# A change to a kernel

A Trainium2 kernel in Tile. Each change is traced through the code before it is run; then its result is given, and at the end why.

## The inputs

The reference program's inputs, by name, type and shape:

~~~text
x: float32 [3125, 256]
src: int32 [50000]
dst: int32 [50000]
edge_attr_128: float32 [50000, 128]
edge_attr_16: float32 [50000, 16]
edge_attr_64: float32 [50000, 64]
edge_weight1: float32 [50000, 1]
L0_gnn_W_in2f: float32 [256, 256]
L0_gnn_Wf1: float32 [64, 256]
L0_gnn_bf1: float32 [256]
L0_gnn_Wf2: float32 [256, 256]
L0_gnn_bf2: float32 [256]
L0_gnn_Wo1: float32 [256, 256]
L0_gnn_bo1: float32 [256]
L0_gnn_Wo2: float32 [256, 256]
L0_gnn_bo2: float32 [256]
L0_ffn_router_w: float32 [8, 256]
L0_ffn_w1: float32 [8, 256, 256]
L0_ffn_b1: float32 [8, 256]
L0_ffn_w2: float32 [8, 256, 256]
L0_ffn_b2: float32 [8, 256]
L1_gnn_W_l: float32 [256, 256]
L1_gnn_b_l: float32 [256]
L1_gnn_W_r: float32 [256, 256]
L1_gnn_b_r: float32 [256]
L1_gnn_W_e: float32 [16, 256]
L1_gnn_att: float32 [4, 64]
L1_gnn_W_res: float32 [256, 256]
L1_gnn_bias: float32 [256]
L1_ffn_Wg: float32 [256, 8]
L1_ffn_bg: float32 [8]
L1_ffn_W1: float32 [8, 256, 1024]
L1_ffn_b1: float32 [8, 1024]
L1_ffn_W2: float32 [8, 1024, 256]
L1_ffn_b2: float32 [8, 256]
L2_gnn_W1: float32 [256, 128]
L2_gnn_b1: float32 [128]
L2_gnn_W2: float32 [128, 64]
L2_gnn_b2: float32 [64]
L2_gnn_W3: float32 [64, 128]
L2_gnn_b3: float32 [128]
L2_gnn_W4: float32 [128, 256]
L2_gnn_b4: float32 [256]
L2_ffn_Wr: float32 [256, 8]
L2_ffn_br: float32 [8]
L2_ffn_W1: float32 [8, 256, 256]
L2_ffn_b1: float32 [8, 256]
L2_ffn_g1: float32 [8, 256]
L2_ffn_be1: float32 [8, 256]
L2_ffn_m1: float32 [8, 256]
L2_ffn_v1: float32 [8, 256]
L2_ffn_W2: float32 [8, 256, 256]
L2_ffn_b2: float32 [8, 256]
L2_ffn_g2: float32 [8, 256]
L2_ffn_be2: float32 [8, 256]
L2_ffn_m2: float32 [8, 256]
L2_ffn_v2: float32 [8, 256]
L2_ffn_Wo: float32 [8, 256, 256]
L2_ffn_bo: float32 [8, 256]
L3_gnn_Wn: float32 [256, 256]
L3_gnn_bn: float32 [256]
L3_gnn_We: float32 [256, 128]
L3_gnn_be: float32 [256]
L3_gnn_attn: float32 [1, 1, 256]
L3_ffn_gate_w: float32 [256, 8]
L3_ffn_gate_b: float32 [8]
L3_ffn_w1: float32 [8, 256, 1024]
L3_ffn_b1: float32 [8, 1024]
L3_ffn_w2: float32 [8, 1024, 256]
L3_ffn_b2: float32 [8, 256]
~~~

## The kernel

This version passes the check below. Parts that the changes do not touch are left out, as marked.

~~~python
import math
from contextlib import ExitStack
import concourse.bass as bass
import concourse.tile as tile
from concourse import mybir
from concourse.masks import make_identity, make_upper_triangular
from concourse._compat import with_exitstack
F32 = mybir.dt.float32
I32 = mybir.dt.int32
BF16 = mybir.dt.bfloat16
U8 = mybir.dt.uint8
FP8 = mybir.dt.float8e4
AF = mybir.ActivationFunctionType
OP = mybir.AluOpType
AX = mybir.AxisListType
PSUM = bass.MemoryType.PSUM
DRAM = bass.MemoryType.DRAM
# ... lines 18 to 20 left out
P = 128
N = 3125
D = 256
KD = D // P
NT = 25
NP = NT * P
E = 50000
EC = (E + P - 1) // P
EL = E - (P - 1) * EC
PR = 2 * P
NPAIR = (E + NT * (PR - 1)) // PR
NB = 2 * NPAIR
NB2 = NB
# ... lines 34 to 40 stand in the diff
B_EA, B_ONE, B_T, B_AT, B_FROM, BW = 0, 16, 17, 18, 19, 32
NEXP = 8
ST = 256
NS = (2 * N + NEXP * (ST - 1)) // ST
DS = 4
NDS = (NT + DS - 1) // DS
NFIX = NT * NDS
NMORE = (E - 1) // P
# ... lines 49 to 51 left out
GROUP_BOUND = "a node tile's index is a sum of at most 24 comparisons"
BLOCKS = [(t, min(4, NT - t)) for t in range(0, NT, 4)]
CAP = math.ceil(1.25 * N / NEXP)
CROWS = (CAP + 15) // 16 * 16
# ... lines 56 to 60 left out
def repeat(ap, n):
    return ap.rearrange("p (o m) -> p o m", o=1).to_broadcast([ap.shape[0], n, ap.shape[1]])
# ... lines 63 to 73 left out
def load_edges(c, t, src, c0=0, n=EC, fill=0.0):
# ... lines 75 to 77 left out
    def rows(p0, p1, dims):
        return bass.AP(tensor=src.tensor, offset=src.offset + (p0 * EC + c0) * d, ap=[[EC * d, p1 - p0]] + dims)
    m = min(n, EL - c0)
    if m == n:
        nc.sync.dma_start(t[:, :n], rows(0, P, dims))
        return
    nc.vector.memset(t[96:, :n], fill)
    for p0, p1 in ((0, 112), (112, P - 1)):
        nc.sync.dma_start(t[p0:p1, :n], rows(p0, p1, dims))
    if m > 0:
        dims[0][1] = m
        nc.sync.dma_start(t[P - 1 :, :m], rows(P - 1, P, dims))
# ... lines 90 to 100 left out
def load_cols(c, pool, ps, src, name):
# ... lines 102 to 104 left out
    rows = pool.tile([m, P], F32, name=name + "_r")
    nc.sync.dma_start(rows, flat.rearrange("(m p) -> m p", p=P))
    pt = ps.tile([P, m], F32, name="pcols")
    nc.tensor.transpose(pt, rows, c.ident[:m, :m])
# ... lines 109 to 111 left out
def layernorm(c, residual, ys=None):
    nc, tc = c.nc, c.tc
    with tc.tile_pool(name="ln", bufs=3) as wp, tc.tile_pool(name="ln1", bufs=1) as w1, tc.tile_pool(
        name="lnps", bufs=3, space=PSUM
    ) as pp:
        mv = w1.tile([P, NT, 2], F32, name="mv")
        for t in range(NT):
            st = wp.tile([P, 6], F32, name="st")
            nc.vector.bn_stats(st, c.x[:, t, :])
            nc.vector.bn_aggr(mv[:, t, :], st)
        rstd = w1.tile([P, NT], F32, name="rstd")
        root = nc.scalar.activation(rstd, mv[:, :, 1], AF.Sqrt, bias=c.eps[:, 0:1])
        nc.vector.reciprocal(rstd, rstd)
        for t in range(NT):
            y = wp.tile([P, D], F32, name="y") if ys is None else ys[:, t, :]
            nc.vector.tensor_scalar(
                y, c.x[:, t, :], mv[:, t, 0:1], rstd[:, t : t + 1], op0=OP.subtract, op1=OP.mult
            )
            pt = pp.tile([P, KD, P], F32, name="pt")
            for k in range(KD):
                nc.tensor.transpose(pt[:, k, :], y[:, k * P : (k + 1) * P], c.ident)
            nc.scalar.copy(c.yT[:, :, t * P : (t + 1) * P], pt)
            if residual:
                nc.vector.tensor_add(c.x[:, t, :], c.x[:, t, :], y)
    return root
def dense(c, ps, t, w, brow=None):
    nc = c.nc
    for k in range(KD):
        nc.tensor.matmul(
            ps, c.yT[:, k, t * P : (t + 1) * P], w[:, k, :], start=(k == 0),
            stop=(k == KD - 1 and brow is None),
        )
    if brow is not None:
# ... lines 145 to 154 left out
def groups_of(c, grp, b, n, engine, top=NT - 1):
# ... lines 156 to 160 left out
def at(ap, reg):
    return ap[:, bass.ds(reg, 1), :].rearrange("p a d -> p (a d)")
def gather(c, out, table, idx):
    return c.nc.gpsimd.indirect_dma_start(
        out=out, out_offset=None, in_=table, in_offset=bass.IndirectOffsetOnAxis(ap=idx, axis=0)
    )
def one_hot(c, out, to):
    c.nc.vector.tensor_scalar(out, c.iota, to, None, op0=OP.is_equal)
def edge_ends(c, keep, wp, key, name, parts):
    nc = c.nc
    ki = wp.tile([P, EC], I32, name="ki")
    load_edges(c, ki, key, fill=NP)
    ti = wp.tile([P, EC], I32, name="ti")
    gf, of, lf = (
# ... lines 175 to 180 left out
    nc.vector.tensor_copy(of, ki)
    return gf, of, lf
def constants(c, cp):
    nc = c.nc
    def iota(shape, pattern, base, cm, name):
        t = cp.tile(shape, F32, name=name)
        nc.gpsimd.iota(t, pattern=pattern, base=base, channel_multiplier=cm, allow_small_or_imprecise_dtypes=True)
        return t
    c.tri = cp.tile([P, P], F32, name="tri")
    make_upper_triangular(nc, c.tri, val=1.0, diag=False)
    c.trib = cp.tile([P, P], BF16, name="trib")
    nc.vector.tensor_copy(c.trib, c.tri)
# ... lines 193 to 198 stand in the diff
    nc = c.nc
    c.pairs = cp.tile([P, NPAIR], F32, name="pairs")
    nc.gpsimd.iota(c.pairs, pattern=[[1, NPAIR]], base=0, channel_multiplier=0, allow_small_or_imprecise_dtypes=True)
    c.one = cp.tile([P, EC], F32, name="one")
    nc.vector.memset(c.one, 1.0)
def edge_places(c, cp, wp, pp, gf, posi, grp, lasts=None, gra=None):
    nc = c.nc
    cnt = cp.tile([P, NT], F32, name="cnt")
    for g in range(NT):
        m = wp.tile([P, EC], F32, name="m")
        nc.vector.tensor_scalar(m, gf, float(g), None, op0=OP.is_equal)
        nc.vector.tensor_reduce(cnt[:, g : g + 1], m, AX.X, OP.add)
        yield
    pre = pp.tile([P, 2, NT], F32, name="pre", bufs=1)
    nc.tensor.matmul(pre[:, 0, :], c.tri, cnt, start=True, stop=True)
    nc.tensor.matmul(pre[:, 1, :], c.ones, cnt, start=True, stop=True)
    ni = cp.tile([P, NT], I32, name="ni")
    nf = cp.tile([P, NT], F32, name="nf")
    nc.vector.tensor_scalar_add(ni, pre[:, 1, :], float(PR - 1))
# ... lines 218 to 222 left out
    if lasts is not None:
# ... lines 224 to 228 left out
    nc.vector.scalar_tensor_tensor(off, first, float(PR), pre[:, 0, :], op0=OP.mult, op1=OP.add)
# ... lines 230 to 233 left out
    for g in range(NT):
        m = wp.tile([P, EC], F32, name="m")
        nc.vector.tensor_scalar(m, gf, float(g), None, op0=OP.is_equal)
# ... lines 237 to 241 left out
    ti = wp.tile([P, EC], I32, name="ti")
    ki = wp.tile([P, EC], I32, name="ki")
# ... lines 244 to 249 left out
    nc.vector.scalar_tensor_tensor(pos, pos, float(NB), a, op0=OP.mult, op1=OP.add)
    r = wp.tile([P, EC], F32, name="r")
    m = wp.tile([P, EC], F32, name="m")
    nc.vector.tensor_tensor_scan(r, one, one, float(NB * P - 1), op0=OP.mult, op1=OP.add)
    nc.vector.tensor_scalar(m, gf, float(NT), None, op0=OP.is_ge)
# ... lines 255 to 266 left out
    if gra is not None:
        nc.vector.tensor_copy(gra.rearrange("p (q i) -> p q i", i=2), bcast(gr, 2))
def put_counts(c, n, after):
    b = c.cdone
    c.cdone = min(b + n, NB)
    if c.cdone > b:
        cs = slice(b, c.cdone)
        with c.tc.issue_after(after.ins):
            put_records(c, c.rec_c, c.crec[:, cs, :], c.cpos[:, cs], "adjacency")
def put_records(c, rec, rc, posi, group):
    nc, tc = c.nc, c.tc
    for j in range(posi.shape[1]):
        st = nc.gpsimd.indirect_dma_start(
            out=rec, out_offset=bass.IndirectOffsetOnAxis(ap=posi[:, j : j + 1], axis=0),
            in_=rc[:, j, :], in_offset=None,
        )
        tc.declare_no_dep(st.ins, group=group, reason="rows of other edges")
        tc.add_to_no_dep_group(group, st.ins)
    return st
# ... lines 286 to 334 left out
def l0_gnn(c, I):
    nc, tc = c.nc, c.tc
    with tc.tile_pool(name="l0", bufs=1) as cp:
# ... lines 338 to 344 left out
        with tc.tile_pool(name="l0c", bufs=2, space=PSUM) as pp:
            bf1 = load_cols(c, cp, pp, I["L0_gnn_bf1"], "bf1")
            bo1 = load_cols(c, cp, pp, I["L0_gnn_bo1"], "bo1")
        with tc.tile_pool(name="l0e", bufs=1) as ep:
            last = l0_messages(c, I, ep, w_in, wf1, bf1, wf2, bf2)
        with tc.tile_pool(name="l0s", bufs=1) as ap, tc.tile_pool(name="l0w", bufs=2) as wp:
# ... lines 351 to 354 left out
            rows = c.rec_a[: NB * P, :].rearrange("(p t) w -> p t w", p=P)
            per = RB_FIRST // (NB // TB2)
            with tc.tile_pool(name="l0ps", bufs=4, space=PSUM) as pp:
# ... lines 358 to 373 left out
            with tc.tile_pool(name="l0ps2", bufs=2, space=PSUM) as pp:
# ... lines 375 to 396 left out
def l0_messages(c, I, ep, w_in, wf1, bf1, wf2, bf2):
    nc, tc = c.nc, c.tc
    zero = ep.tile([P, AW], F32, name="zmsg")
    nc.gpsimd.memset(zero, 0.0)
    nc.gpsimd.memset(zero[:, D : D + 1], -1.0)
    rows = c.rec_a[: NB * P, :].rearrange("(p t) w -> p t w", p=P)
# ... lines 403 to 408 left out
    with tc.tile_pool(name="l0x", bufs=2) as wp, tc.tile_pool(name="l0d", bufs=1) as dp, tc.tile_pool(
        name="l0dw", bufs=1
    ) as dw, tc.tile_pool(name="l0p", bufs=2, space=PSUM) as pp:
# ... lines 412 to 416 left out
        t0 = E // PR * 2
# ... lines 418 to 436 left out
        with tc.tile_pool(name="l0y", bufs=1) as yp, tc.tile_pool(name="l0yw", bufs=2) as yw:
            c.yT = yp.tile([P, KD, NP], F32, name="yT")
            root = layernorm(c, residual=True)
            with tc.tile_pool(name="l0q", bufs=1, space=PSUM) as qp:
# ... lines 441 to 447 left out
        tc.add_manual_dep(
            both.ins, root.ins.name,
            mybir.DependencyInfo(mybir.DependencyClass.NoSync, mybir.DependencyReason.DATA),
            reason="the square roots have another set",
        )
        with tc.tile_pool(name="l0g", bufs=4) as gp, tc.tile_pool(name="l0dp", bufs=1, space=PSUM) as qp:
# ... lines 454 to 465 left out
            with tc.issue_after(both.ins):
# ... lines 467 to 471 left out
                for b in range(0, EC, TB2):
# ... lines 473 to 496 left out
                    last = put_records(c, c.rec_a, g[:, :n, :], posi[:, b : b + n], "by src")
# ... lines 498 to 500 left out
def logits_of(c, cp, w, brow, name):
    nc, tc = c.nc, c.tc
    lg = cp.tile([P, NT, NEXP], F32, name=name)
    with tc.tile_pool(name=name + "ps", bufs=1, space=PSUM) as pp:
# ... lines 505 to 531 left out
def one_hot8(c, cp, xf, r, name):
    nc = c.nc
    oh = cp.tile([P, NT, NEXP], F32, name=name)
    nc.vector.tensor_tensor(
        oh, repeat(c.iota[:, :NEXP], NT), xf[:, :, r : r + 1].to_broadcast([P, NT, NEXP]), OP.is_equal
    )
    return oh
def add_biases(c, comb, b, name):
    nc, tc = c.nc, c.tc
    with tc.tile_pool(name=name, bufs=2) as wp, tc.tile_pool(name=name + "ps", bufs=2, space=PSUM) as pp:
# ... lines 542 to 551 left out
def hidden(c, pp, hT, w, inT, n, m, act, bufs=3):
# ... lines 553 to 558 left out
def expert_out(c, pp, hT, w, t0, nt, comb, e):
    nc = c.nc
    kc = w.shape[1]
    for j in range(nt):
# ... lines 563 to 565 left out
        xt = c.x[:, t0 + j, :]
        nc.vector.scalar_tensor_tensor(xt, po, comb[:, t0 + j, e : e + 1], xt, op0=OP.mult, op1=OP.add)
def route(c, cp, xf):
# ... lines 569 to 577 left out
    with tc.tile_pool(name="rtps", bufs=1, space=PSUM) as pp:
# ... lines 579 to 586 left out
        run = cp.tile([P, NEXP, NT], F32, name="rrun")
# ... lines 588 to 591 left out
    ni = cp.tile([P, NEXP], I32, name="rni")
    nf = cp.tile([P, NEXP], F32, name="rnf")
    nc.vector.tensor_scalar_add(ni, run[:, :, NT - 1], float(ST - 1))
    nc.vector.tensor_single_scalar(ni, ni, ST.bit_length() - 1, op=OP.logical_shift_right)
# ... lines 596 to 599 left out
    bi = c.supers
    ex = cp.tile([1, NS], F32, name="rex")
    nc.vector.memset(ex, 0.0)
    for e in range(1, NEXP):
        nc.vector.scalar_tensor_tensor(ex, bi, first[0:1, e : e + 1], ex, op0=OP.is_ge, op1=OP.add)
    exi = cp.tile([1, NS], I32, name="rexi")
    nc.vector.tensor_copy(exi, ex)
    base = cp.tile([P, NEXP], F32, name="rbase")
    nc.vector.tensor_scalar(base, first, float(ST), -1.0, op0=OP.mult, op1=OP.add)
# ... lines 609 to 611 left out
    spare = c.rspare
    rows, to = [], []
    for r in range(2):
# ... lines 615 to 618 left out
        ri = cp.tile([P, NT], I32, name=f"rri{r}")
        nc.vector.tensor_copy(ri, row)
        last = cp.tile([P, 1], F32, name=f"rlast{r}")
        sp = spare[:, r : r + 1]
        nc.vector.tensor_sub(last, row[:, NT - 1 :], sp)
        nc.vector.scalar_tensor_tensor(last, last, real, sp, op0=OP.mult, op1=OP.add)
        ti = cp.tile([P, NT], I32, name=f"rti{r}")
        nc.vector.tensor_copy(ti, ri)
        nc.vector.tensor_copy(ti[:, NT - 1 :], last)
# ... lines 628 to 649 stand in the diff
        with tc.tile_pool(name="moe", bufs=2) as wp, tc.tile_pool(name="moeps", bufs=2, space=PSUM) as pp:
            side = beside(wp, pp) if beside else iter(())
            for b in range(NS):
                (es,) = groups_of(c, exi, b, 1, SPE, NEXP - 1)
                (ev,) = groups_of(c, exi, b, 1, DVE, NEXP - 1)
                wa = wp.tile([P, KD, hid], F32, name="ew1")
                wb = wp.tile([P, mc, D], F32, name="ew2")
                b2 = wp.tile([P, D], F32, name="eb2")
                nc.sync.dma_start(
                    wa, I[w1n][bass.ds(es, 1)].rearrange("o (c p) n -> p (o c) n", p=P)
                )
                nc.sync.dma_start(
                    wb, I[w2n][bass.ds(es, 1)].rearrange("o (c p) n -> p (o c) n", p=P)
                )
                nc.sync.dma_start(b2, I[b2n][bass.ds(es, 1)].to_broadcast([P, D]))
# ... lines 665 to 674 stand in the diff
                    nc.vector.tensor_copy(bT[:, :, s * P : (s + 1) * P], pt)
                hT = wp.tile([P, mc, ST], F32, name="hT")
                for m in range(mc):
                    hidden(
                        c, pp, hT, wa, bT, ST, m,
                        lambda o, i, m=m, bc=bc: nc.scalar.activation(o, i, AF.Gelu, bias=bc[:, m : m + 1]),
                        bufs=2,
                    )
                    next(side, None)
                for s in range(SR):
                    po = pp.tile([P, D], F32, name="po", bufs=2)
                    for m in range(mc):
                        nc.tensor.matmul(po, hT[:, m, s * P : (s + 1) * P], wb[:, m, :], start=(m == 0), stop=(m == mc - 1))
                        if m % 2:
                            next(side, None)
# ... lines 690 to 699 stand in the diff
                    v = wp.tile([P, D], F32, name="vr")
                    last = gather(c, v, c.obuf, ri[:, t : t + 1])
                    xt = c.x[:, t, :]
                    nc.vector.scalar_tensor_tensor(xt, v, w[:, t : t + 1], xt, op0=OP.mult, op1=OP.add)
    return last
def adjacency_places(c, cp):
    nc, tc = c.nc, c.tc
    W = DS * P
    row = lambda name, dt=F32: cp.tile([P, NB], dt, name=name)
    at_, to = c.ends[:, :, 0], c.ends[:, :, 1]
    ti, si = row("ai", I32), row("asi", I32)
    S, dl, valid = row("aS"), row("adl"), row("avalid")
    nc.vector.tensor_copy(ti, to)
# ... lines 713 to 718 left out
    nc.vector.tensor_scalar(c.crec[:, :, 1], dl, float(-W // 2), None, op0=OP.add)
    u = row("au")
    nc.vector.tensor_scalar(u, c.gra, float(NT), None, op0=OP.mult)
    nc.vector.scalar_tensor_tensor(c.crec[:, :, 2], S, float(DS), u, op0=OP.mult, op1=OP.add)
    nc.vector.memset(c.crec[:, :, 3], 0.0)
    same, last, one = row("asame"), row("alast"), row("aone")
# ... lines 725 to 727 left out
    nc.vector.memset(last[:, NB - 1 :], 1.0)
    nc.vector.tensor_scalar(last[:, : NB - 1], same[:, 1:], -1.0, 1.0, op0=OP.mult, op1=OP.add)
# ... lines 730 to 734 left out
    R, n, ni, more, k, B = row("aR"), row("an"), row("ani", I32), row("amore"), row("ak"), row("aB")
    with tc.tile_pool(name="adps", bufs=2, space=PSUM) as pp:
        for s in range(NDS):
            oh = cp.tile([P, NB], BF16, name="aoh", bufs=2)
            nc.vector.scalar_tensor_tensor(oh, S, float(s), valid, op0=OP.is_equal, op1=OP.mult)
            pre = pp.tile([P, NB], F32, name="apre")
            nc.tensor.matmul(pre, tri, oh, start=True, stop=True)
# ... lines 742 to 744 left out
            nc.vector.tensor_scalar(ni, R, float(P - 1), None, op0=OP.add)
# ... lines 746 to 748 left out
            nc.vector.tensor_mul(n, n, last)
# ... lines 750 to 754 left out
            nc.vector.tensor_add(R, R, pre)
            nc.vector.tensor_scalar(more, R, float(P), None, op0=OP.is_ge)
            nc.vector.tensor_scalar(k, c.gra, float(NDS), float(s), op0=OP.mult, op1=OP.add)
            nc.vector.scalar_tensor_tensor(n, n, float(NFIX - 1), k, op0=OP.add, op1=OP.subtract)
            nc.vector.tensor_mul(n, n, more)
            nc.vector.tensor_add(n, n, k)
            nc.vector.scalar_tensor_tensor(R, n, float(P), R, op0=OP.mult, op1=OP.add)
# ... lines 762 to 768 left out
    nc.vector.scalar_tensor_tensor(pos, R, float(NSLOT), n, op0=OP.mult, op1=OP.add)
# ... lines 770 to 778 left out
def adjacency(c, keep):
# ... lines 780 to 785 left out
    ui = keep.tile([1, NSLOT], I32, name="cui")
    nc.vector.tensor_copy(ui, rec[0:1, :, 2])
    io = keep.tile([P, W], BF16, name="ciota")
    nc.gpsimd.iota(io, pattern=[[1, W]], base=-W // 2, channel_multiplier=0, allow_small_or_imprecise_dtypes=True)
    is_ = keep.tile([P, P], BF16, name="ciotas")
    nc.gpsimd.iota(is_, pattern=[[1, P]], base=0, channel_multiplier=0, allow_small_or_imprecise_dtypes=True)
    def work(wp, pp):
# ... lines 793 to 816 left out
        for k0 in range(NFIX, NSLOT, 6):
            regs = groups_of(c, ui, k0, 6, DVE, NT * NT - 1)
            for j in range(6):
                ps, a, b = counts(k0 + j, W)
                nc.tensor.matmul(ps, a, b, start=True, stop=True)
                o = c.adj[:, bass.ds(regs[j], DS), :].rearrange("p a d -> p (a d)")
# ... lines 823 to 825 left out
def l0_ffn(c, I):
    nc, tc = c.nc, c.tc
    with tc.tile_pool(name="f0", bufs=1) as cp:
        zero = cp.tile([P, D], F32, name="zero0")
        nc.vector.memset(zero, 0.0)
        nc.scalar.dma_start(c.tbuf.rearrange("(t p) d -> p t d", p=P), repeat(zero, NS * ST // P + 2))
        ys = cp.tile([P, NT, D], F32, name="ys")
        c.yT = cp.tile([P, KD, NP], F32, name="yT")
        layernorm(c, residual=True, ys=ys)
        rwT = cp.tile([P, KD, NEXP], F32, name="rwT")
        with tc.tile_pool(name="f0ps", bufs=1, space=PSUM) as pp:
# ... lines 837 to 843 left out
        pr = softmax8(c, cp, lg)
        mx, xf = top8(c, cp, pr)
        s = cp.tile([P, NT], F32, name="s2")
        nc.vector.tensor_add(s, mx[:, :, 0], mx[:, :, 1])
        nc.vector.tensor_scalar_max(s, s, 1e-12)
        nc.vector.reciprocal(s, s)
        w0 = cp.tile([P, NT], F32, name="w0")
        w1 = cp.tile([P, NT], F32, name="w1")
# ... lines 852 to 858 stand in the diff
        with tc.tile_pool(name="adjp", bufs=1) as ap:
            adjacency_places(c, ap)
        c.cdone = 0
        put_counts(c, C_MOE, last)
        c.fetched = moe(c, I, ("L0_ffn_w1", "L0_ffn_b1", "L0_ffn_w2", "L0_ffn_b2"), rows, exi, w0, w1, D)
def split3(c, out, v, rest):
    nc = c.nc
    nc.vector.tensor_copy(out[:, 0], v)
# ... lines 867 to 877 left out
def unpack_records(c):
# ... lines 879 to 881 left out
    rows = c.rec_b[: NB * P, :].rearrange("(p t) w -> p t w", p=P)
    with tc.tile_pool(name="unp", bufs=3) as wp, tc.tile_pool(name="unps", bufs=2, space=PSUM) as pp:
        for b in range(0, NB2, CH):
            rb = wp.tile([P, CH, BW], F32, name="urb")
            nc.sync.dma_start(rb, rows[:, b : b + CH, :])
# ... lines 887 to 907 left out
def running_max(c, wp, pp, heads, lg, grp, nm, sel, mrun):
# ... lines 909 to 922 left out
    for gq in groups:
        pb = pp.tile([P, 2, 2, P], F32, name="pb")
        (q0, h0), (q1, _) = gq
        mask = repeat(nm[:, 2 * q0 : 2 * q0 + 2, :].rearrange("p j e -> p (j e)"), 2) if q0 == q1 else nm[
# ... lines 927 to 929 left out
        for i, (q, h) in enumerate(gq):
# ... lines 931 to 934 left out
        to = tm[:, q0, h0 : h0 + 2] if q0 == q1 else tm[:, q0 : q0 + 2, 0]
        nc.vector.tensor_reduce(to, pb.rearrange("p i k e -> p i (k e)"), AX.X, OP.max)
# ... lines 937 to 963 left out
def edge_parts(c, cp, out, v):
    nc = c.nc
    ind = cp.tile([P, 2], F32, name="ep_i")
    for k in range(2):
        cols = [g for g in range(8) if PART_W[g] > k]
        for n, g in enumerate(cols):
# ... lines 970 to 980 left out
def l1_gnn(c, I):
# ... lines 982 to 984 left out
    HW = H * CW
# ... lines 986 to 989 left out
    with tc.tile_pool(name="l1n", bufs=1) as cp:
# ... lines 991 to 997 left out
        for j in range(P // 16):
            nc.sync.dma_start(heads(w_f[16 * j : 16 * j + 16, :])[:, :, :C], cols(I["L1_gnn_W_e"]))
        w_e = cp.tile([P, HW], BF16, name="w_e")
        att2 = cp.tile([P, D], F32, name="att2")
        nc.vector.tensor_scalar(att2, att, 0.2, None, op0=OP.mult)
        def linear(wp, v):
            q = wp.tile([P, D], F32, name="lin")
            nc.vector.tensor_mul(cols(q), heads(v)[:, :, :C], cols(att2))
            nc.vector.tensor_reduce(heads(v)[:, :, C], cols(q), AX.X, OP.add)
        with tc.tile_pool(name="l1y", bufs=1) as yp:
            c.yT = yp.tile([P, KD, NP], F32, name="yT")
            layernorm(c, residual=False)
            with tc.tile_pool(name="l1ps0", bufs=2, space=PSUM) as pp, tc.tile_pool(name="l1w0", bufs=2) as wp:
                linear(wp, w_f)
                edge_parts(c, cp, w_e, w_f)
                w_l = load_w(c, yp, I["L1_gnn_W_l"], "w_l")
                w_r = load_w(c, yp, I["L1_gnn_W_r"], "w_r")
                w_res = load_w(c, yp, I["L1_gnn_W_res"], "w_res")
                b_l = load_rows(c, yp, I["L1_gnn_b_l"], "b_l")
                b_r = load_rows(c, yp, I["L1_gnn_b_r"], "b_r")
                bias = load_rows(c, yp, I["L1_gnn_bias"], "bias1")
                for t in range(NT):
                    ts = slice(t * P, (t + 1) * P)
# ... lines 1021 to 1025 left out
                    nc.sync.dma_start(c.tab1[ts, :], xl)
                for t in range(NT):
                    ts = slice(t * P, (t + 1) * P)
# ... lines 1029 to 1042 left out
                    nc.sync.dma_start(c.tabr[ts, :], res)
        unpack_records(c)
        rows = c.rec_b[: NB * P, :].rearrange("(p t) w -> p t w", p=P)
        with tc.tile_pool(name="l1", bufs=1) as kp, tc.tile_pool(name="l1w", bufs=2) as wp, tc.tile_pool(
            name="l1ps", bufs=2, space=PSUM
        ) as pp:
            sel = make_sel(c, kp, TB2 * H)
            x3 = xr.rearrange("p t k d -> p t (k d)")
            def fetch(b):
# ... lines 1052 to 1057 left out
                nc.sync.dma_start(k.rb, rows[:, b : b + TB2, :])
                k.g = g = wp.tile([P, TB2, AW1], F32, name="g1", bufs=4)
                for j in range(TB2):
                    last = gather(c, g[:, j, :HW], c.tab1, c.src[:, b + j : b + j + 1])
                put_counts(c, C_BLOCK, last)
# ... lines 1063 to 1082 left out
            def scores(k, j):
                if j % half == 0:
                    k.s = wp.tile([P, half, D], F32, name="s1", bufs=3)
# ... lines 1086 to 1088 left out
                to = at(x3, k.gpe[j // 2])
                for i in range(3):
                    nc.tensor.matmul(z, k.ohT[:, j, :], to[:, i * HW : (i + 1) * HW], start=False, stop=(i == 2))
                nc.scalar.activation(cols(k.s[:, j % half, :]), heads(z)[:, :, :C], AF.Relu, scale=0.8)
                nc.scalar.copy(k.lin[:, j, :], heads(z)[:, :, C])
            def logits(k, j0):
                nc.vector.tensor_mul(k.s, k.s, repeat(att, half))
                lg = k.lg[:, j0 * H : (j0 + half) * H]
                nc.vector.tensor_reduce(lg, k.s.rearrange("p j (h c) -> p (j h) c", h=H), AX.X, OP.add)
                nc.vector.tensor_add(lg, lg, k.lin[:, j0 : j0 + half, :].rearrange("p j h -> p (j h)"))
# ... lines 1099 to 1117 left out
            half = TB2 // 2
# ... lines 1119 to 1125 left out
            for b in range(0, NB2, TB2):
                n2 = fetch(b + 2 * TB2) if b + 2 * TB2 < NB2 else None
                k.sc, mp = running_max(c, wp, pp, H, k.lg, k.grp, k.nm, sel, mrun)
                for j in range(half if n else 0):
# ... lines 1130 to 1133 left out
                for j in range(half):
                    if n:
                        scores(n, half + j)
                    messages(k, 2 * j)
                    messages(k, 2 * j + 1)
                if n:
                    logits(n, half)
# ... lines 1141 to 1145 left out
def l1_nodes(c, acc, mrun, xr, w_e, att):
# ... lines 1147 to 1149 left out
    HW = H * CW
    heads = lambda v: v[:, :HW].rearrange("p (h c) -> p h c", h=H)
    cols = lambda v: v.rearrange("p (h c) -> p h c", h=H)
    with tc.tile_pool(name="l1e", bufs=1) as cp, tc.tile_pool(name="l1v", bufs=2) as wp:
        xl = cp.tile([P, NT, HW], F32, name="xl")
        res = cp.tile([P, NT, D], F32, name="res")
        for t0 in range(0, NT, 5):
            ts = slice(t0 * P, (t0 + 5) * P)
            nc.sync.dma_start(xl[:, t0 : t0 + 5, :], c.tab1[ts, :].rearrange("(t p) d -> p t d", p=P))
            nc.sync.dma_start(res[:, t0 : t0 + 5, :], c.tabr[ts, :].rearrange("(t p) d -> p t d", p=P))
# ... lines 1160 to 1167 left out
        with tc.tile_pool(name="l1ps2", bufs=2, space=PSUM) as pp:
# ... lines 1169 to 1196 left out
            for t in range(NT):
# ... lines 1198 to 1210 left out
                xt = c.x[:, t, :]
                nc.vector.scalar_tensor_tensor(xt, zf, -1.0, xt, op0=OP.add, op1=OP.add)
        nc.scalar.activation(c.dinv, c.dinv, AF.Sqrt)
        nc.vector.reciprocal(c.dinv, c.dinv)
def l1_ffn(c, I, keep):
    nc, tc = c.nc, c.tc
    beside = adjacency(c, keep)
    with tc.tile_pool(name="f1", bufs=1) as cp:
# ... lines 1219 to 1227 stand in the diff
            mx, xf = top8(c, yp, lg)
            ex = yp.tile([P, NT], F32, name="ex2")
            nc.vector.tensor_sub(ex, mx[:, :, 1], mx[:, :, 0])
            nc.scalar.activation(ex, ex, AF.Exp)
            nc.vector.tensor_scalar_add(w0, ex, 1.0)
# ... lines 1233 to 1240 stand in the diff
        grp = groups_of(c, c.grp_b, b // 2, TB // 2, DVE)
        for j in range(TB):
            g = wp.tile([P, f], F32, name=f"g2_{f}", bufs=8)
            gather(c, g, table, c.src[:, b + j : b + j + 1])
            oh = wp.tile([P, P], F32, name="oh2", bufs=3)
            one_hot(c, oh, c.edge[:, b + j, 1:2])
            ps = pp.tile([P, f], F32, name="pagg", bufs=4)
# ... lines 1248 to 1250 left out
def l2_gather(c, I):
    nc, tc = c.nc, c.tc
    with tc.tile_pool(name="l2", bufs=1) as cp, tc.tile_pool(name="l2w", bufs=3) as wp:
        c.yT = cp.tile([P, KD, NP], F32, name="yT")
        layernorm(c, residual=False)
        with tc.tile_pool(name="l2ps", bufs=1, space=PSUM) as pp:
            l2_gather_convs(c, I, cp, wp, pp)
def l2_gather_convs(c, I, cp, wp, pp):
    nc, tc = c.nc, c.tc
    w1 = load_w(c, cp, I["L2_gnn_W1"], "gw1")
# ... lines 1261 to 1279 left out
    for t in range(NT):
        ps = pp.tile([P, 128], F32, name="pn", bufs=2)
        dense(c, ps, t, w1)
# ... lines 1283 to 1322 left out
def l2_gnn(c, I):
    nc, tc = c.nc, c.tc
    with tc.tile_pool(name="l2", bufs=1) as cp, tc.tile_pool(name="l2w", bufs=2) as wp, tc.tile_pool(
        name="l2ps", bufs=2, space=PSUM
    ) as pp:
        for t0 in range(0, NT, 5):
            nc.scalar.dma_start(
                c.xsave[t0 * P : (t0 + 5) * P, :].rearrange("(t p) d -> p t d", p=P), c.x[:, t0 : t0 + 5, :]
# ... lines 1331 to 1336 left out
        for t0 in range(0, NT, 5):
# ... lines 1338 to 1341 left out
def l2_adjacency_convs(c, I, cp, wp, pp):
    nc, tc = c.nc, c.tc
    w1 = load_w(c, cp, I["L2_gnn_W1"], "gw1")
# ... lines 1345 to 1375 left out
    with tc.tile_pool(name="l2y", bufs=1) as yp:
        t1 = yp.tile([P, NT, 3, 128], BF16, name="t1")
        c.yT = yp.tile([P, KD, NP], F32, name="yT")
        layernorm(c, residual=False)
# ... lines 1380 to 1400 left out
    with tc.tile_pool(name="l2z", bufs=1) as zp:
# ... lines 1402 to 1438 left out
def l2_ffn(c, I):
    nc, tc = c.nc, c.tc
    with tc.tile_pool(name="f2", bufs=1) as cp:
        c.yT = cp.tile([P, KD, NP], F32, name="yT")
        layernorm(c, residual=False)
# ... lines 1444 to 1448 left out
        with tc.tile_pool(name="f2w", bufs=2) as wp, tc.tile_pool(name="f2ps", bufs=2, space=PSUM) as pp:
# ... lines 1450 to 1463 left out
            for e in range(NEXP):
                w1 = load_w(c, wp, I["L2_ffn_W1"][e], "ew1")
# ... lines 1466 to 1482 left out
def l3_gnn(c, I):
    nc, tc = c.nc, c.tc
    SW = D + 1
    with tc.tile_pool(name="l3", bufs=1) as cp:
# ... lines 1487 to 1491 left out
        with tc.tile_pool(name="l3y", bufs=1) as yp:
# ... lines 1493 to 1498 left out
            with tc.tile_pool(name="l3ps0", bufs=2, space=PSUM) as pp, tc.tile_pool(name="l3w0", bufs=2) as wp:
# ... lines 1500 to 1514 left out
        with tc.tile_pool(name="l3w", bufs=3) as wp, tc.tile_pool(name="l3ps", bufs=2, space=PSUM) as pp:
# ... lines 1516 to 1551 left out
        with tc.tile_pool(name="l3e", bufs=2) as wp:
# ... lines 1553 to 1559 left out
def l3_ffn(c, I, out):
# ... lines 1561 to 1563 left out
    with tc.tile_pool(name="f3", bufs=1) as cp:
        zero = cp.tile([P, D + 1], F32, name="zero")
# ... lines 1566 to 1573 left out
        ys = cp.tile([P, NT, D + 1], F32, name="ys")
        layernorm(c, residual=False, ys=ys[:, :, :D])
# ... lines 1576 to 1584 left out
        with tc.tile_pool(name="f3ps0", bufs=1, space=PSUM) as pp:
# ... lines 1586 to 1605 left out
        nc.vector.tensor_scalar(kept, pos, float(CAP), None, op0=OP.is_lt)
# ... lines 1607 to 1610 left out
        nc.vector.tensor_scalar(row, pos, float(CAP - 1), 0.0, op0=OP.min, op1=OP.max)
        nc.vector.tensor_add(row, row, base)
        rowi = cp.tile([P, NT], I32, name="rowi")
        nc.vector.tensor_copy(rowi, row)
        spare = c.fspare
        to = cp.tile([P, NT], F32, name="to")
        nc.vector.tensor_sub(to, row, spare)
        nc.vector.tensor_mul(to, to, kept)
        nc.vector.tensor_add(to, to, spare)
        toi = cp.tile([P, NT], I32, name="toi")
        nc.vector.tensor_copy(toi, to)
        nc.vector.tensor_mul(ys[:, :, D], mx[:, :, 0], kept)
        with tc.tile_pool(name="f3w", bufs=2) as wp, tc.tile_pool(name="f3ps", bufs=2, space=PSUM) as pp:
            for t in range(NT):
                st = nc.gpsimd.indirect_dma_start(
                    out=c.buf, out_offset=bass.IndirectOffsetOnAxis(ap=toi[:, t : t + 1], axis=0),
                    in_=ys[:, t, :], in_offset=None,
                )
                tc.declare_no_dep(st.ins, group="tokens", reason="rows of other tokens")
                tc.add_to_no_dep_group("tokens", st.ins)
            parts = [(s, min(P, CROWS - s)) for s in range(0, CROWS, P)]
            for e in range(NEXP):
                w1 = load_w(c, wp, I["L3_ffn_w1"][e], "ew1")
                w2 = load_w(c, wp, I["L3_ffn_w2"][e], "ew2")
                b2 = load_rows(c, wp, I["L3_ffn_b2"][e], "b23")
                bT = wp.tile([P, KD, CROWS], F32, name="bT")
                bxs = []
                for s, n in parts:
                    bx = wp.tile([P, D + 1], F32, name="bx", bufs=10)
                    bxs.append(bx)
                    nc.sync.dma_start(bx[:n, :], c.buf[e * CROWS + s : e * CROWS + s + n, :])
                    pt = pp.tile([P, D], F32, name="pyt")
                    for k in range(KD):
                        nc.tensor.transpose(pt[:, k * P : k * P + n], bx[:n, k * P : (k + 1) * P], c.ident[:n, :n])
                    nc.scalar.copy(bT[:, :, s : s + n], pt.rearrange("p (k d) -> p k d", k=KD)[:, :, :n])
                hT = wp.tile([P, MC, 512], F32, name="hT")
                for m in range(MC):
                    i = e * MC + m
                    hidden(
                        c, pp, hT, w1, bT, CROWS, m,
                        lambda o, a, i=i: nc.scalar.activation(o, a, AF.Relu, bias=b1[:, i : i + 1]),
                    )
                for (s, n), bx in zip(parts, bxs):
# ... lines 1654 to 1657 left out
                    yo = wp.tile([P, D], F32, name="yo", bufs=4)
                    v = yo[:n, :]
                    nc.vector.tensor_scalar(v, po[:n, :], bx[:n, D:], None, op0=OP.mult)
                    mask = wp.tile([P, D], I32, name="mask3")
                    k = mask[:n, :]
                    nc.vector.tensor_tensor(k, v, v, OP.not_equal)
                    nc.vector.copy_predicated(v, k, zero[:n, :D])
# ... lines 1665 to 1668 left out
                    nc.sync.dma_start(c.ybuf[e * CROWS + s : e * CROWS + s + n, :], v)
            for t in range(NT):
                v = wp.tile([P, D], F32, name="v3o", bufs=6)
                nc.gpsimd.indirect_dma_start(
                    out=v, out_offset=None, in_=c.ybuf,
                    in_offset=bass.IndirectOffsetOnAxis(ap=rowi[:, t : t + 1], axis=0),
# ... lines 1675 to 1678 left out
                n = min(P, N - t * P)
# ... lines 1680 to 1683 left out
def gnn_ffn_kernel(ctx: ExitStack, tc: tile.TileContext, I, out: bass.AP):
# ... lines 1685 to 1687 left out
    dp = ctx.enter_context(tc.tile_pool(name="dram", bufs=1, space=DRAM))
    cp = ctx.enter_context(tc.tile_pool(name="const", bufs=1))
    c.rec_a = dp.tile([NB * P + EC, AW], F32, name="rec_a")
    c.rec_b = dp.tile([NB * P + EC, BW], F32, name="rec_b")
    c.rec_c = dp.tile([NSLOT * P + NB * P, 4], F32, name="rec_c")
    c.to_rows = dp.tile([NB2, P], BF16, name="to_rows")
    c.xsave = dp.tile([NP, D], F32, name="xsave")
    c.tab0 = dp.tile([NP, D], F32, name="tab0")
    c.tab1 = dp.tile([NP, D + 4], F32, name="tab1")
    c.tabr = dp.tile([NP, D], F32, name="tabr")
    c.tab2a = dp.tile([NP, 128], F32, name="tab2a")
    c.tab2b = dp.tile([NP, 64], F32, name="tab2b")
    c.tab2c = dp.tile([NP, 64], F32, name="tab2c")
# ... lines 1701 to 1706 stand in the diff
    c.x = cp.tile([P, NT, D], F32, name="x")
    nc.gpsimd.memset(c.x[:, NT - 1, :], 0.0)
    last = (NT - 1) * P
    for t0 in range(0, NT - 1, 6):
        nc.sync.dma_start(
            c.x[:, t0 : t0 + 6, :], I["x"][t0 * P : (t0 + 6) * P, :].rearrange("(t p) d -> p t d", p=P)
        )
    nc.sync.dma_start(c.x[: N - last, NT - 1, :], I["x"][last:N, :])
    c.ident = cp.tile([P, P], F32, name="ident")
    make_identity(nc, c.ident)
    c.iota = cp.tile([P, P], F32, name="iota")
    nc.gpsimd.iota(c.iota, pattern=[[1, P]], base=0, channel_multiplier=0, allow_small_or_imprecise_dtypes=True)
# ... lines 1719 to 1725 left out
    c.many = cp.tile([1, 1], I32, name="many")
# ... lines 1727 to 1729 left out
    nc.gpsimd.iota(c.row, pattern=[[0, 1]], base=0, channel_multiplier=1, allow_small_or_imprecise_dtypes=True)
    c.less = cp.tile([P, 2], F32, name="less")
    for k in range(2):
        nc.vector.tensor_scalar(c.less[:, k : k + 1], c.row, float(k), -1.0, op0=OP.is_gt, op1=OP.mult)
    constants(c, cp)
    c.grp_a = cp.tile([1, NPAIR], I32, name="grp_a")
    c.grp_b = cp.tile([1, NPAIR], I32, name="grp_b")
    c.src = cp.tile([P, NB2], I32, name="src")
    c.edge = cp.tile([P, NB2, 2], F32, name="edge")
    c.dinv = cp.tile([P, NT], F32, name="dinv")
    with tc.tile_pool(name="arec", bufs=1) as ap:
        c.crec = ap.tile([P, NB, 4], F32, name="crec")
        c.cpos = ap.tile([P, NB], I32, name="cpos")
        nc.gpsimd.iota(c.cpos, pattern=[[P, NB]], base=NSLOT * P, channel_multiplier=1)
        with tc.tile_pool(name="ends", bufs=1) as ep:
            c.ends = ep.tile([P, NB, 2], F32, name="ends")
            c.gra = ep.tile([P, NB], F32, name="gra")
            with tc.tile_pool(name="brec", bufs=1) as bp:
                c.brec = bp.tile([P, EC, BW], F32, name="brec")
                c.bpos = bp.tile([P, EC], I32, name="bpos")
# ... lines 1750 to 1752 left out
    with tc.tile_pool(name="adj", bufs=1) as ap:
# ... lines 1754 to 1759 left out
def kernel(**inputs):
# ... lines 1761 to 1771 left out
    out = nc.dram_tensor("out_0_dram", (N, D), F32, kind="ExternalOutput").ap()
# ... lines 1773 to 1775 left out
    return r.results[0]["out_0_dram"]
~~~

## The check

Each version is built for the chip and then run in the instruction-level simulator with its race detector on. The run must end, and the outputs must be finite and agree with the reference within bounds. A version can fail by a data race, a semaphore race, a deadlock, NaN or inf, wrong values, a read of memory that it has not written, or a refusal by the build. The simulator fills memory that was never written with NaN and refuses most reads of bytes that still belong to an earlier tile. Tile gives a tile its slot at its first write; tiles of one tag take their slots in the order in which the code first writes them, while other ready work may be reordered; a deadlock over slots is found when the kernel is built.

## Change 1, to the kernel above

~~~diff
--- before.py
+++ after.py
@@ -34,7 +34,7 @@
 TB = 4
 TB2 = 8
 RB_FIRST = 5 * (NB // TB2)
-C_MOE = 32
+C_MOE = 0
 C_START = 80
 C_BLOCK = 7
 AW = D + 2
@@ -193,6 +193,8 @@
     c.real = iota([P, 1], [[0, 1]], (NT - 1) * P, 1, "real")
     nc.vector.tensor_scalar(c.real, c.real, float(N), None, op0=OP.is_lt)
     c.supers = iota([1, NS], [[1, NS]], 0, 0, "supers")
+    c.ids = iota([P, NT], [[P, NT]], 0, 1, "ids")
+    c.nowhere = iota([P, 1], [[0, 1]], 2 * NP, 1, "nowhere")
     c.rspare = iota([P, 2], [[P, 2]], NS * ST, 1, "rspare")
     c.fspare = iota([P, NT], [[P, NT]], NEXP * CROWS, 1, "fspare")
 def sort_consts(c, cp):
@@ -628,22 +630,30 @@
         rows.append(ri)
         to.append(ti)
     return rows, to, exi
-def scatter_rows(c, ys, to, group):
-    nc, tc = c.nc, c.tc
-    for t in range(NT):
-        for r in range(2):
-            st = nc.gpsimd.indirect_dma_start(
-                out=c.tbuf, out_offset=bass.IndirectOffsetOnAxis(ap=to[r][:, t : t + 1], axis=0),
-                in_=ys[:, t, :], in_offset=None,
-            )
-            tc.declare_no_dep(st.ins, group=group, reason="rows of other entries")
-            tc.add_to_no_dep_group(group, st.ins)
+def scatter_rows(c, ys, to, group, out, ids=None):
+    nc, tc = c.nc, c.tc
+    half = NT // 2
+    order = [(t, r) for t in range(NT) for r in range(2)]
+    if ids is not None:
+        order = [(t, r) for r in range(2) for t in range(NT)]
+    for t, r in order:
+        if ids is not None and t in (0, half):
+            ts = slice(t, half if t == 0 else NT)
+            nc.vector.tensor_scalar(ys[:, ts, D], ids[:, ts], float(r * NP), None, op0=OP.add)
+        st = nc.gpsimd.indirect_dma_start(
+            out=out, out_offset=bass.IndirectOffsetOnAxis(ap=to[r][:, t : t + 1], axis=0),
+            in_=ys[:, t, :], in_offset=None,
+        )
+        tc.declare_no_dep(st.ins, group=group, reason="rows of other entries")
+        tc.add_to_no_dep_group(group, st.ins)
     return st
-def moe(c, I, pre, rows, exi, w0, w1, hid, beside=None):
+def moe(c, I, pre, rows, exi, w0, w1, hid, beside=None, back=False):
     nc, tc = c.nc, c.tc
     w1n, b1n, w2n, b2n = pre
     mc = hid // P
     SR = ST // P
+    tbuf = c.tbuf1 if back else c.tbuf
+    wide = D + 1 if back else D
     with tc.tile_pool(name="moe1", bufs=1) as cp:
         with tc.tile_pool(name="moeps0", bufs=1, space=PSUM) as pp:
             b1 = load_cols(c, cp, pp, I[b1n], "b1c")
@@ -665,10 +675,12 @@
                 bc = wp.tile([P, mc], F32, name="eb1")
                 nc.vector.tensor_copy(bc, at(b1.rearrange("p (e m) -> p e m", m=mc), ev))
                 bT = wp.tile([P, KD, ST], F32, name="bT")
+                bxs = []
                 for s in range(SR):
-                    bx = wp.tile([P, D], F32, name="bx", bufs=4)
+                    bx = wp.tile([P, wide], F32, name="bx", bufs=6)
+                    bxs.append(bx)
                     r0 = b * ST + s * P
-                    nc.sync.dma_start(bx, c.tbuf[r0 : r0 + P, :])
+                    nc.sync.dma_start(bx, tbuf[r0 : r0 + P, :])
                     pt = pp.tile([P, KD, P], F32, name="pbx", bufs=2)
                     for k in range(KD):
                         nc.tensor.transpose(pt[:, k, :], bx[:, k * P : (k + 1) * P], c.ident)
@@ -690,10 +702,38 @@
                     next(side, None)
                     yo = wp.tile([P, D], F32, name="yo", bufs=4)
                     nc.vector.tensor_add(yo, po, b2)
+                    if back:
+                        bi = wp.tile([P, 1], I32, name="bi", bufs=6)
+                        nc.vector.tensor_copy(bi, bxs[s][:, D:])
+                        st = nc.gpsimd.indirect_dma_start(
+                            out=c.obuf1, out_offset=bass.IndirectOffsetOnAxis(ap=bi, axis=0), in_=yo, in_offset=None
+                        )
+                        tc.declare_no_dep(st.ins, group="results", reason="rows of other entries")
+                        tc.add_to_no_dep_group("results", st.ins)
+                        continue
                     r0 = b * ST + s * P
                     nc.sync.dma_start(c.obuf[r0 : r0 + P, :], yo)
             for _ in side:
                 pass
+        if back:
+            with tc.tile_pool(name="moer", bufs=4) as wp:
+                for t0 in range(0, NT, 4):
+                    n = min(4, NT - t0)
+                    rows_of = N - t0 * P if n == 1 else P
+                    for r, w in enumerate((w0, w1)):
+                        v = wp.tile([P, 4, D], F32, name="vb")
+                        r0 = r * NP + t0 * P
+                        if n == 1:
+                            nc.sync.dma_start(v[:rows_of, 0, :], c.obuf1[r0 : r0 + rows_of, :])
+                        else:
+                            nc.sync.dma_start(v, c.obuf1[r0 : r0 + n * P, :].rearrange("(t p) d -> p t d", p=P))
+                        for j in range(n):
+                            t = t0 + j
+                            xt = c.x[:rows_of, t, :]
+                            nc.vector.scalar_tensor_tensor(
+                                xt, v[:rows_of, j, :], w[:rows_of, t : t + 1], xt, op0=OP.mult, op1=OP.add
+                            )
+            return None
         with tc.tile_pool(name="moer", bufs=8) as wp:
             for t in range(NT):
                 for ri, w in zip(rows, (w0, w1)):
@@ -852,7 +892,7 @@
         nc.vector.tensor_mul(w0, mx[:, :, 0], s)
         nc.vector.tensor_mul(w1, mx[:, :, 1], s)
         rows, to, exi = route(c, cp, xf)
-        last = scatter_rows(c, ys, to, "L0 tokens")
+        last = scatter_rows(c, ys, to, "L0 tokens", c.tbuf)
         with tc.issue_after(last.ins):
             cs = slice(RB_FIRST, EC)
             last = put_records(c, c.rec_b, c.brec[:, cs, :], c.bpos[:, cs], "by dst")
@@ -1219,9 +1259,13 @@
         w0 = cp.tile([P, NT], F32, name="w0")
         w1 = cp.tile([P, NT], F32, name="w1")
         with tc.tile_pool(name="f1y", bufs=1) as yp:
-            ys = yp.tile([P, NT, D], F32, name="ys")
+            zero = yp.tile([P, D + 1], F32, name="zero1")
+            nc.vector.memset(zero[:, :D], 0.0)
+            nc.vector.tensor_copy(zero[:, D:], c.nowhere)
+            nc.scalar.dma_start(c.tbuf1.rearrange("(t p) d -> p t d", p=P), repeat(zero, NS * ST // P + 2))
+            ys = yp.tile([P, NT, D + 1], F32, name="ys")
             c.yT = yp.tile([P, KD, NP], F32, name="yT")
-            layernorm(c, residual=False, ys=ys)
+            layernorm(c, residual=False, ys=ys[:, :, :D])
             wg = load_w(c, yp, I["L1_ffn_Wg"], "wg")
             bg = load_rows(c, yp, I["L1_ffn_bg"], "bg")
             lg = logits_of(c, yp, wg, bg, "lg1f")
@@ -1233,8 +1277,8 @@
             nc.vector.reciprocal(w0, w0)
             nc.vector.tensor_mul(w1, ex, w0)
             rows, to, exi = route(c, cp, xf)
-            scatter_rows(c, ys, to, "L1 tokens")
-        moe(c, I, ("L1_ffn_W1", "L1_ffn_b1", "L1_ffn_W2", "L1_ffn_b2"), rows, exi, w0, w1, 1024, beside)
+            scatter_rows(c, ys, to, "L1 tokens", c.tbuf1, c.ids)
+        moe(c, I, ("L1_ffn_W1", "L1_ffn_b1", "L1_ffn_W2", "L1_ffn_b2"), rows, exi, w0, w1, 1024, beside, True)
 def aggregate(c, wp, pp, acc, table, f):
     nc = c.nc
     for b in range(0, NB2, TB):
@@ -1701,6 +1745,8 @@
     c.tab2d = dp.tile([NP, 128], F32, name="tab2d")
     c.tab3 = dp.tile([NP, D + 2], F32, name="tab3")
     c.tbuf = dp.tile([NS * ST + 2 * P, D], F32, name="tbuf")
+    c.tbuf1 = dp.tile([NS * ST + 2 * P, D + 1], F32, name="tbuf1")
+    c.obuf1 = dp.tile([2 * NP + P, D], F32, name="obuf1")
     c.obuf = dp.tile([NS * ST, D], F32, name="obuf")
     c.buf = dp.tile([NEXP * CROWS + NP, D + 1], F32, name="buf")
     c.ybuf = dp.tile([NEXP * CROWS, D], F32, name="ybuf")
~~~

### Trace

1. The hunks, in order.
 - `C_MOE` goes from 32 to 0.
 - Two constants are added, `c.ids` [P, NT] and `c.nowhere` [P, 1].
 - `scatter_rows` takes `out` and `ids`. With ids it runs r outermost and writes column D of `ys` in two halves.
 - `moe` takes `back`: source `tbuf1`, `bx` of width 257 with 6 slots, list `bxs`.
 - In the back path a `bi` index tile and a scatter of `yo` into `c.obuf1` replace the store to `obuf`. Plain loads of `obuf1` through tag `vb` replace the gathers.
 - `l0_ffn` passes `c.tbuf`.
 - `l1_ffn` fills `tbuf1` from `zero1` and widens `ys` to 257.
 - DRAM tiles `tbuf1` and `obuf1` are added.

2. Does `C_MOE = 0` lose adjacency records? NPAIR = 56375 // 256 = 220, so NB = 440. `put_counts(c, 0, last)` leaves `c.cdone` at 0, and `if c.cdone > b` skips the body. There are 55 fetches of 7, which is 385; with `C_START` of 80 the sum is 465, at least 440. The use of `C_START` is in left-out lines, but the old sum without it, 32 + 385 = 417, would have missed 440, so either it is used or a flush exists there. On the printed numbers the records complete at fetch 52 (80 + 364 = 444).

3. Are the ids right? `iota([P, NT], [[P, NT]], 0, 1)` gives 128t + p. The add of `r * NP` gives 0..3199 for r = 0 and 3200..6399 for r = 1. fp32 holds these exactly, and `tensor_copy` to I32 recovers them. `nowhere` gives 6400 + p, at most 6527; `obuf1` has 2·3200 + 128 = 6528 rows. All indices are in bounds.

4. Can the second pass overwrite column D while the first pass still reads it? At r = 0, t = 0 the vector engine writes tiles 0..11, and at t = 12 tiles 12..24. At r = 1, t = 0 it rewrites tiles 0..11 with ids + 3200. The twelve scatters of r = 0 read `ys[:, t, :]`, so Tile has a write-after-read edge from each to the vector write. The no-dep group names only the scatters, and the vector write is not a member. The order holds.

5. Who writes `tbuf1` before `bx` loads it? The fill DMA covers NS·ST/P + 2 = 66 row blocks (NS = 8290 // 256 = 32, 8192 rows plus 256). `zero[:, :D]` and `zero[:, D:]` are both written first. The fill is outside the group "L1 tokens", so every scatter follows it. The last node tile has 53 real nodes; the others go to `rspare`, rows 8192 and above, each row once, and no block reads those. Each loaded row therefore holds either a token with its id or zeros with 6400 + p.

6. Does the `bx` or `bi` ring block? A block takes two `bx` and two `bi`; `bxs[s]` is last read in the same block by `nc.vector.tensor_copy(bi, bxs[s][:, D:])`. With 6 slots three blocks fit, and a release never waits on a later first write. The copy is SBUF to SBUF, [P, 1], legal on the vector engine. No deadlock shows here.

7. Does the read-back touch rows never written? For t0 = 0 the load takes rows 0..511; for t0 = 12, rows 1536..2047; for t0 = 24, n = 1 and rows_of = 3125 − 3072 = 53, so rows 3072..3124 (6272..6324 for r = 1). Each real pair (r, node) owns one slot and so one row. The pad ids 3125..3199 are neither written nor read. Partitions 53..127 of `vb` and of `c.x` in the last tile are left alone by `[:rows_of]`. The loads are outside "results" and depend on its writers.

8. Space: with slots rounded up to 32 bytes, `ys` grows by 128 bytes per partition, `bx` by 6·1056 − 4·1024 = 2240, `zero1` adds 1056, `bi` and the two constants are small, and `vb` takes 16 KiB after the `moe` pool closes. The whole total cannot be formed from the printed lines; PSUM tags are unchanged.

9. Do two scatters into `obuf1` ever write the same row? 8192 slots hold 6250 entries, so 1942 slots are fill. A fill slot at partition p always carries 6400 + p, whichever block it lies in. With 128 values for 1942 slots, the rows repeat about 15 times. Within one DMA the 128 indices differ, so the Trainium skill's DMA rule of unique indices within one DMA is kept. Across DMAs they coincide.

10. Are those repeats ordered? `declare_no_dep(st.ins, group="results", ...)` removes the edge between scatters. What remains is mainly slot reuse: `yo` has 4 slots, so if they are released in order, scatter k + 4 follows scatter k. Scatters k to k + 3 have no such edge. Trailing blocks: an expert with n entries takes ceil(n/256) blocks, so with entries spread roughly evenly about 28 or 29 of 32 are used. A wholly unused block sends its s = 0 and s = 1 scatters both to rows 6400..6527, at k and k + 1. An expert's last block with fewer than 129 tokens does likewise for some partitions.

11. Does the shared issuing queue order them? The Trainium skill's DMA page says that two DMAs through the same engine are not ordered in their writes, and that only a completion semaphore orders them. Nothing between k and k + 1 waits on k. So two writes to the same DRAM bytes are unordered, and the group's reason, "rows of other entries", is untrue for fill rows.

12. Do other scatters share spare rows? `cpos` gives NSLOT·P + 128j + p, `rspare` gives each r its own 128, `fspare` one row per node. All of those are distinct, so the printed scatters do not show that shared spare rows are tolerated.

13. Weighing: no load reads rows 6400 and above, so values should be right. The fault is a write-write race on the dump rows, met in the L1 experts with any wholly unused block. It escapes only if the detector honours the no-dep group without looking at rows. The forecast is a data race, with a pass the main alternative.

Verdict before the run: it fails with a data race (chance of passing: 42 in 100).

### Result

The version failed with a data race.

~~~text
RaceCondition: Single-core race (core 0)
WRITE(obuf1_75) without proper synchronization with prior op WRITE(obuf1_75) that updates DMASW5_49 to 4464, but this WRITE only waited on DMASW5_49 >= 4448. Both are SDMA packets (numbered per (queue, engine) ring, over the whole run, in the order their producers registered them): prior is packet #2229 on SWDGE queue 0 (qPoolDynamic) engine 6; current is packet #2230 on SWDGE queue 0 (qPoolDynamic) engine 6: same ring (engine 6), but no packet from #2229 up to (not including) #2230 carries DMB or WB, and a bit on the later packet itself orders nothing before it. Remedy: DMB or WB on the earli [cut]
Prior Instruction I-38429 :  PL DMACopy wait:S[DVE_49]>=6521 out=[dt.float32@obuf1_75_set:[[256, 6528], [1, 256]]] in=[dt.float32@yo_38423_set:[[256, 128], [1, 256]], dt.int32@bi_38425_set:[[1, 128], [1, 1]], R[Pool_last_index_38427]] queue=qPoolDynamic mode=Copy oob_is_err=True cce_op=AluOpType.bypass single_packet=False ant_dge_precooked=False  update:S[DMASW5_49]+=16
Current Instruction I-38503 :  PL DMACopy wait:S[DVE_49]>=6531 out=[dt.float32@obuf1_75_set:[[256, 6528], [1, 256]]] in=[dt.float32@yo_38497_set:[[256, 128], [1, 256]], dt.int32@bi_38499_set:[[1, 128], [1, 1]], R[Pool_last_index_38501]] queue=qPoolDynamic mode=Copy oob_is_err=True cce_op=AluOpType.bypass single_packet=False ant_dge_precooked=False  update:S[DMASW6_49]+=16
~~~

## Trying a fix

Steps 9 to 11 found it: I-38429 and I-38503 both write `obuf1_75` unordered; the latter waits for 4448 on DMASW5_49, the former raises it to 4464. Each fill slot needs its own dump row, chosen where `bi` is made. The remedy line is cut.

~~~diff
--- before.py
+++ after.py
@@ -705,5 +705,9 @@
                     if back:
                         bi = wp.tile([P, 1], I32, name="bi", bufs=6)
-                        nc.vector.tensor_copy(bi, bxs[s][:, D:])
+                        spare = wp.tile([P, 1], F32, name="bspare")
+                        nc.vector.tensor_scalar(
+                            spare, bxs[s][:, D:], float(2 * NP), float(b * ST + s * P), op0=OP.is_ge, op1=OP.mult
+                        )
+                        nc.vector.tensor_add(bi, bxs[s][:, D:], spare)
                         st = nc.gpsimd.indirect_dma_start(
                             out=c.obuf1, out_offset=bass.IndirectOffsetOnAxis(ap=bi, axis=0), in_=yo, in_offset=None
@@ -1747,5 +1751,5 @@
     c.tbuf = dp.tile([NS * ST + 2 * P, D], F32, name="tbuf")
     c.tbuf1 = dp.tile([NS * ST + 2 * P, D + 1], F32, name="tbuf1")
-    c.obuf1 = dp.tile([2 * NP + P, D], F32, name="obuf1")
+    c.obuf1 = dp.tile([2 * NP + NS * ST, D], F32, name="obuf1")
     c.obuf = dp.tile([NS * ST, D], F32, name="obuf")
     c.buf = dp.tile([NEXP * CROWS + NP, D + 1], F32, name="buf")
~~~

A fill slot now goes to row 6400 + 256b + 128s + p, at most 14591 of 14592 rows, and real ids stay below 6400, so no two scatters share a row and the group's reason holds. All sums are exact in fp32. New are a two-slot [P, 1] tile and about 8 MB of DRAM. The remaining risk is the read-back of `obuf1`, whose loads the first failure may have hidden. Chance of passing: 85 in 100.

The patched version passed the check.

The pass confirms that giving each fill slot its own row of `obuf1` cures the race without new order between scatters; it was not run on a chip. The change is kept whole, at the price of two vector operations in place of one copy per scatter and 8064 more DRAM rows. Column D of the fill of `tbuf1` could instead carry distinct ids per row block. The two hunks were tested only together. A row of its own for every fill slot may be more than the rule asks: as step 10 says, if the four slots of `yo` are released in order, scatter k + 4 follows scatter k, and then only scatters closer than that need different rows.

## Why change 1 failed

The Trainium skill's DMA page says that two DMAs through the same engine are not ordered in their writes; the wait on a completion semaphore orders them. A no-dep group takes that wait away, so members that nothing else orders must write different rows, and padding counts as rows too. Before the change each slot's `yo` went to its own row, `c.obuf[r0 : r0 + P, :]`, so fill slots never met.

On a chip only the dump rows would be left undefined. The loads stop at rows 3124 and 6324, so results would stand; not run.

The trace in hindsight. Steps 9 to 11 decide the case. Step 10 is loose once and false once. "about 28 or 29 of 32 are used" does not follow from a roughly even spread: at an even split 6250/8 is about 781 and ceil(781/256) = 4, so all 32 are used. "fewer than 129 tokens" should be fewer than 128, since 128 tokens fill s = 0 and leave no partition shared between the block's two scatters. Step 13's "any wholly unused block" is narrower than needed: a last block of 13 tokens shares partitions 13 to 127 between s = 0 and s = 1, so even that even split collides.

Step 2 rested on left-out uses of `C_START`; the patched version keeps `C_MOE = 0` and passes, which clears it in the simulator. Step 13's doubt is settled: the detector compares writes despite the no-dep group.

To carry over. When scatters are declared free of dependencies because they write different rows, count the padding entries as well: within one DMA, and across all DMAs that no wait orders, no two spare slots may share a destination row.
